# A change to a kernel

A Trainium2 kernel in raw Bass. Each change is traced through the code before it is run; then its result is given, and at the end why.

## The inputs

The reference program's inputs, by name, type and shape:

~~~text
L0_attn_x: float32 [4, 1024, 128]
L0_attn_W_qkv_v: float32 [32, 128]
L0_attn_W_qkv_u: float32 [384, 32]
L0_attn_W_o_v: float32 [32, 128]
L0_attn_W_o_u: float32 [128, 32]
L0_ffn_gate_w1: float32 [128, 128]
L0_ffn_gate_b1: float32 [128]
L0_ffn_gate_w2: float32 [8, 128]
L0_ffn_gate_b2: float32 [8]
L0_ffn_W1: float32 [512, 128]
L0_ffn_b1: float32 [512]
L0_ffn_W2: float32 [128, 512]
L0_ffn_b2: float32 [128]
L0_ffn_TW1: float32 [8, 512, 128]
L0_ffn_Tb1: float32 [8, 512]
L0_ffn_TW2: float32 [8, 128, 512]
L0_ffn_Tb2: float32 [8, 128]
L1_attn_Wq: float32 [128, 128]
L1_attn_Wk: float32 [128, 128]
L1_attn_Wv: float32 [128, 128]
L1_ffn_Wqkv: float32 [6, 128, 3072]
L1_ffn_q_scale: float32 [6, 64]
L1_ffn_k_scale: float32 [6, 64]
L1_ffn_Wo: float32 [6, 1024, 128]
L1_ffn_ln_g: float32 [6, 128]
L1_ffn_ln_b: float32 [6, 128]
L1_ffn_W1: float32 [6, 128, 682]
L1_ffn_b1: float32 [6, 682]
L1_ffn_W2: float32 [6, 341, 128]
L1_ffn_b2: float32 [6, 128]
~~~

## The kernel

This version passes the check below. Parts that the changes do not touch are left out, as marked.

~~~python
from contextlib import ExitStack
import concourse.bass as bass
import numpy as np
from concourse import mybir
F32 = mybir.dt.float32
BF16 = mybir.dt.bfloat16
ALU = mybir.AluOpType
ACT = mybir.ActivationFunctionType
AX_X = mybir.AxisListType.X
P = 128
BATCH, SEQ, DIM = 4, 1024, 128
TOKENS = BATCH * SEQ
TILES = TOKENS // P
TPB = SEQ // P
CH = 512
CHUNKS = TOKENS // CH
HEADS = 16
HD = DIM // HEADS
RANK = 32
FF, EXPERTS = 512, 8
DEPTH, DH, WIN = 6, 64, 32
# ... lines 22 to 29 left out
GH = 4
GROUPS = BATCH * HEADS // GH
SM_SCALE = 1.0 / float(np.sqrt(np.float32(HD)))
FIRST = 1
def ds(start, n):
    return bass.ds(start, n)
def semaphores(nc, ctx, tag):
# ... lines 37 to 40 left out
    def sem(name, start=FIRST):
        taken.append(nc.alloc_semaphore(f"{tag}_{name}"))
        if start:
            nc.sync.sem_inc(taken[-1], start)
        return taken[-1]
    ctx.callback(clear)
    return sem
def layer_norm_pe(nc, pe, stat, ones, resid, sq, ln, n):
    pe.wait_ge(ln["resid"], n + 1 + FIRST)
    nc.tensor.matmul(stat[:, 0, :], ones[:, :], resid[:, :], start=True, stop=True).then_inc(ln["mean"], 1)
    pe.wait_ge(ln["sq"], n + 1 + FIRST)
    nc.tensor.matmul(stat[:, 1, :], ones[:, :], sq[:, :], start=True, stop=True).then_inc(ln["var"], 1)
def layer_norm_act(nc, act, stat, sd, eps, ln, n):
    act.wait_ge(ln["var"], n + 1 + FIRST)
    act.wait_ge(ln["inv"], n + FIRST)
    nc.scalar.activation(sd[:, :], stat[:, 1, :], ACT.Sqrt, bias=eps[:, 0:1]).then_inc(ln["sd"], 1)
def layer_norm_dve(nc, dve, stat, resid, sq, sd, out, ln, n):
    dve.wait_ge(ln["mean"], n + 1 + FIRST)
    nc.vector.tensor_tensor(resid[:, :], resid[:, :], stat[:, 0, :], ALU.subtract).then_inc(ln["cent"], 1)
    dve.wait_ge(ln["cent"], n + 1 + FIRST)
    nc.vector.tensor_tensor(sq[:, :], resid[:, :], resid[:, :], ALU.mult).then_inc(ln["sq"], 1)
    dve.wait_ge(ln["sd"], n + 1 + FIRST)
    nc.vector.reciprocal(sd[:, :], sd[:, :]).then_inc(ln["inv"], 1)
    dve.wait_ge(ln["inv"], n + 1 + FIRST)
    nc.vector.tensor_tensor(out, resid[:, :], sd[:, :], ALU.mult).then_inc(ln["out"], 1)
def build(nc, A, out_dram):
    with ExitStack() as whole:
        def keep(name, shape, dt=F32):
            return whole.enter_context(nc.sbuf_tensor(name, shape, dt))
        XT = keep("XT", [P, TOKENS])
# ... lines 71 to 76 stand in the diff
        with ExitStack() as ctx:
            loaded = semaphores(nc, ctx, "s0")("loaded", 0)
            with nc.Block() as block:
                @block.sync
# ... lines 81 to 87 stand in the diff
                    nc.vector.memset(eps[:, :], EPS)
        with ExitStack() as ctx:
            vals = ctx.enter_context(nc.sbuf_tensor("a1_vals", [P, TILES, HEADS, HD + 1], F32))
# ... lines 91 to 107 stand in the diff
            return ctx.enter_context(nc.sbuf_tensor(f"{tag}p_{name}", shape, dt))
        sem = semaphores(nc, ctx, f"{tag}p")
        KD = RANK if low_rank else DIM
        wdown = sb("wdown", [DIM, RANK])
        w = sb("w", [KD, 3 * DIM])
        src = sb("src", [KD, CH])
        part = sb("part", [P, 2, 3, CH], BF16)
        rest = sb("rest", [P, 2, 2, CH])
        p_src = ctx.enter_context(nc.psum_tensor(f"{tag}p_psrc", [P, CH], F32))
        p_qk = ctx.enter_context(nc.psum_tensor(f"{tag}p_pqk", [P, 2, CH], F32))
        p_v = ctx.enter_context(nc.psum_tensor(f"{tag}p_pv", [P, 4, DIM], F32))
        weights, down, src_ready = sem("weights", 0), sem("down"), sem("src_ready")
        projected, first, rest1 = sem("projected"), sem("first"), sem("rest1")
        second, third, v_ready, v_kept = sem("second"), sem("third"), sem("v_ready"), sem("v_kept")
        stored = [sem("q_stored", 0), sem("k_stored", 0)]
        with nc.Block() as block:
            @block.sync
            def _(sp):
                if low_rank:
                    sp.dma_start(wdown[:, :], A["qkv_down"]).then_inc(weights, 16)
                    sp.dma_start(w[:, :], A["qkv_up"]).then_inc(weights, 16)
                else:
                    sp.dma_start(w[:, 0:DIM], A["wq"]).then_inc(weights, 16)
                    sp.dma_start(w[:, DIM:2 * DIM], A["wk"]).then_inc(weights, 16)
                    sp.dma_start(w[:, 2 * DIM:3 * DIM], A["wv"]).then_inc(weights, 16)
                for c in range(CHUNKS):
# ... lines 134 to 142 left out
            def _(pe):
                pe.wait_ge(weights, 32 if low_rank else 48)
                with pe.Fori(0, CHUNKS) as c:
# ... lines 146 to 155 left out
                    for t in range(4):
                        mm = nc.tensor.matmul(p_v[:, t, :], src[:, t * P:(t + 1) * P],
# ... lines 158 to 160 left out
            def _(act):
                with act.Fori(0, CHUNKS) as c:
                    if low_rank:
                        act.wait_ge(down, c + 1 + FIRST)
                        act.wait_ge(v_ready, c + FIRST)
                        nc.scalar.copy(src[:, :], p_src[0:RANK, :]).then_inc(src_ready, 1)
                    else:
                        act.wait_ge(v_ready, c + FIRST)
                        nc.scalar.copy(src[:, :], XT[:, ds(c * CH + X0, CH)]).then_inc(src_ready, 1)
                    act.wait_ge(v_ready, c + 1 + FIRST)
                    nc.scalar.copy(vals[:, ds(c * 4, 4), :, 0:HD],
                                   p_v[:, :, :].rearrange("p t (h d) -> p t h d", h=HEADS)).then_inc(v_kept, 1)
# ... lines 173 to 191 left out
def attention(nc, A, tag, vals, attn, q_parts, k_parts, ident, causal):
    PAIRED, BUFS = 2, 3
    with ExitStack() as ctx:
        def sb(name, shape, dt=F32):
            return ctx.enter_context(nc.sbuf_tensor(f"{tag}_{name}", shape, dt))
        sem = semaphores(nc, ctx, f"{tag}")
        QS = sb("QS", [P, BUFS, GH, SEQ], BF16)
        KS = sb("KS", [P, BUFS, GH, SEQ], BF16)
# ... lines 200 to 255 left out
        with nc.Block() as block:
# ... lines 257 to 273 left out
                def copy(g, b):
                    src = vals[:, ds(g // 4 * TPB, TPB), ds(g % 4 * GH, GH), :]
                    nc.gpsimd.tensor_copy(V[b][:, :, :, 0:HD + 1], src).then_inc(v_ready, 1)
# ... lines 277 to 359 left out
            def _(pe):
# ... lines 361 to 496 left out
                dst = turned(use)
                for t in range(4):
                    mm = nc.tensor.transpose(dst[:, t, :, :].rearrange("p h d -> p (h d)"),
# ... lines 500 to 502 left out
            def _(act):
# ... lines 504 to 510 left out
                def keep_out(u, before):
                    act.wait_ge(weighted, before + 1 + FIRST)
                    act.wait_ge(o_turned, u + 1 + FIRST)
                    nc.scalar.copy(osum[:, :], p_o[:, :]).then_inc(o_kept, 1)
                def step(s, g, b):
# ... lines 516 to 518 left out
                    for pair in range(PAIRED):
# ... lines 520 to 526 left out
                        nc.scalar.activation(probs[:, s % 2, 2 * pair:2 * pair + 2, c0:CH],
                                             p_s[:, pair, :, c0:CH], ACT.Exp,
                                             scale=SM_SCALE).then_inc(exped, 1)
                act.wait_ge(ones_set, 1 + FIRST)
                rows_of(0, 0)
                for s in range(NS):
                    step(s, 0, 0)
                with act.Fori(0, (GROUPS - 1) // BUFS) as i:
                    for b in range(BUFS):
                        for s in range(NS):
# ... lines 537 to 561 stand in the diff
                def _(sp):
                    sp.dma_start(wdown[:, :], A["o_down"]).then_inc(weights, 16)
# ... lines 564 to 725 stand in the diff
    PPB = SEQ // PAIR
    PAIRS = DEPTH * PPL
    BCOLS = SEQ + 1
    KCH = [(0, P), (P, 2 * P), (2 * P, DI)]
    QH = 4
    with ExitStack() as ctx:
        def sb(name, shape, dt=F32):
            return ctx.enter_context(nc.sbuf_tensor(f"w_{name}", shape, dt))
        sem = semaphores(nc, ctx, "w")
# ... lines 735 to 737 left out
        wo = sb("wo", [P, INNER // P, DIM])
        w1 = sb("w1", [P, 2 * DI])
        w2 = sb("w2", [P, 3, DIM])
        vecs = sb("vecs", [P, 10])
        scales = sb("scales", [P, DEPTH * 4])
        rot = sb("rot", [P, 4, SEQ])
# ... lines 744 to 746 left out
        center = sb("center", [P, P])
# ... lines 748 to 754 left out
        sq = sb("sq", [P, 8, 2, PAIR])
# ... lines 756 to 775 left out
        V = sb("V", [P, 2, INNER])
# ... lines 777 to 781 left out
        rs0 = sb("rs0", [P, PAIR])
        rsh = sb("rsh", [P, PAIR])
        gl = sb("gl", [P, 3, PAIR])
        hid = sb("hid", [P, 3, PAIR])
        p_a = ctx.enter_context(nc.psum_tensor("w_pa", [P, 4, CH], F32))
        p_r = [ctx.enter_context(nc.psum_tensor(f"w_pr{j}", [P, 2, PAIR], F32)) for j in range(3)]
        p_c = ctx.enter_context(nc.psum_tensor("w_pc", [P, 2, PAIR], F32))
        UNIT_BANK = (p_r[2], p_r[0], p_r[1], p_r[2], p_r[0], p_r[1], p_r[2], p_r[0])
        N2_BANK = p_r[1]
        T_BANK = p_r[2]
        F_BANK = (p_r[0], p_r[1], p_r[2])
        RK_BANK = (p_r[0], p_r[1], p_r[2], p_r[0])
# ... lines 794 to 817 left out
        with nc.Block() as block:
# ... lines 819 to 1077 left out
                def centre(m):
                    pe.wait_ge(S["x1"], m + 1 + FIRST)
                    nc.tensor.matmul(p_c[:, 1, :], center[:, :], x1[:, 0:PAIR], start=True,
                                     stop=True).then_inc(S["cx"], 1)
                def variance(m):
                    pe.wait_ge(S["xsq"], m + 1 + FIRST)
                    nc.tensor.matmul(p_c[:, 0, :], ones[:, :], xsq[:, :], start=True, stop=True).then_inc(S["var"], 1)
# ... lines 1085 to 1159 left out
                def square(u, m):
                    act.wait_ge(S[f"read{u}"], m + 1 + FIRST)
                    if u == 0:
                        act.wait_ge(S["n2"], m + FIRST)
                    nc.scalar.square(sq[:, u, :, :], UNIT_BANK[u][:, :, :]).then_inc(S[f"sq{u}"], 1)
# ... lines 1165 to 1193 left out
                def gelu(m):
                    nc.scalar.preload_act_table(ACT.Gelu)
                    act.wait_ge(S["vecs"], m // PPL * 16 + 16)
                    act.wait_ge(S["hid"], m + FIRST)
                    for k in range(3):
                        act.wait_ge(S["f1" if k == 2 else "f0"], m + 1 + FIRST)
                        n = KCH[k][1] - KCH[k][0]
                        op = nc.scalar.activation(gl[0:n, k, :], F_BANK[k // 2][0:n, k % 2, :], ACT.Gelu,
                                                  bias=vecs[0:n, 7 + k:8 + k])
                        if k:
                            op.then_inc(S[("gl01", "gl")[k - 1]], 1)
# ... lines 1205 to 1272 left out
            def _(dve):
# ... lines 1274 to 1414 left out
                def turn(n, attend, finish, late, early):
# ... lines 1416 to 1450 left out
                    if finish:
                        gate(n - 2)
                    if late:
                        scale_k(n)
                    if finish:
                        second_residual(n - 2)
                    if early:
                        for u in range(4):
                            products(u, n + 1)
                for u in range(4):
                    products(u, 0)
                turn(0, False, False, True, True)
                turn(1, True, False, True, True)
                with nc.Fori(0, PAIRS - 4, engines=bass.OrderedEngineSet([dve.engine]), hint_back_edge=True) as i:
                    turn(i + 2, True, True, True, True)
                turn(PAIRS - 2, True, True, True, True)
# ... lines 1467 to 1507 stand in the diff
    k, q = np.arange(P)[:, None], np.arange(P)[None, :]
    causal = np.stack([ident, np.where(q > k, f32(NEG), f32(0)), np.where(k > q, f32(NEG), f32(0))], 1).astype(f32)
    r = np.arange(P) % WIN
    c = np.arange(WIN)
    before = np.where(c[None, :] < r[:, None], f32(-1e30), f32(0))
    own = np.where(c[None, :] > r[:, None], f32(-1e30), f32(0))
    pairs = SEQ // (2 * P)
    wmask = np.zeros((P, pairs, 2, 4, 2, WIN), f32)
    wmask[:, :, :, :, 0] = before[:, None, None, None]
    wmask[:, :, :, :, 1] = own[:, None, None, None]
    wmask[0:WIN, 0, 0, :, 0] = f32(-1e30)
    wmask = wmask.reshape(P, 8, 2 * P)
    notfirst = np.ones((P, pairs), f32)
    notfirst[:, 0] = 0
    center = (ident - f32(1.0 / DIM)).astype(f32)
# ... lines 1523 to 1531 left out
    half = np.arange(0, DH, 2, dtype=f32)
    inv_freq = (f32(1.0) / f32(10000.0) ** (half / f32(DH))).astype(f32)
    t = np.arange(SEQ, dtype=f32)
    freqs = (t[:, None] * inv_freq[None, :]).astype(f32)
    base = ((half + f32(0.4 * DH)) / f32(1.4 * DH)).astype(f32)
    power = ((t - SEQ // 2) / f32(WIN // 2)).astype(f32)
    scale = (base[None, :] ** power[:, None]).astype(f32)
    cos, sin = np.cos(freqs).astype(f32), np.sin(freqs).astype(f32)
    inv = f32(1.0) / scale
# ... lines 1541 to 1571 left out
    experts = np.stack([ffn(i["L0_ffn_TW1"][e], i["L0_ffn_TW2"][e], i["L0_ffn_Tb1"][e], i["L0_ffn_Tb2"][e])
                        for e in range(EXPERTS)], 1)
# ... lines 1574 to 1598 left out
    A = {k[3:]: nc.dram_tensor(k, v.shape, mybir.dt.from_np(v.dtype), kind="ExternalInput").ap()
         for k, v in arrays.items()}
    out = nc.dram_tensor("out_dram", (DIM, TOKENS), F32, kind="ExternalOutput").ap()
# ... lines 1602 to 1604 left out
~~~

## The check

Each version is built for the chip and then run in the instruction-level simulator with its race detector on. The run must end, and the outputs must be finite and agree with the reference within bounds. A version can fail by a data race, a semaphore race, a deadlock, NaN or inf, wrong values, a read of memory that it has not written, or a refusal by the build. The simulator fills memory that was never written with NaN and refuses most reads of bytes that still belong to an earlier tile.

## Change 1, to the kernel above

~~~diff
--- before.py
+++ after.py
@@ -71,6 +71,7 @@
         X0 = 0
         ident = keep("ident", [P, P])
         ones = keep("ones", [P, P])
+        center = keep("center", [P, P])
         eps = keep("eps", [P, 1])
         q_parts = nc.dram_tensor("q_parts", [BATCH * P, PARTS, SEQ], BF16, kind="Internal").ap()
         k_parts = nc.dram_tensor("k_parts", [BATCH * P, PARTS, SEQ], BF16, kind="Internal").ap()
@@ -81,7 +82,8 @@
                 def _(sp):
                     sp.dma_start(XT[:, X0:X0 + TOKENS], A["x"]).then_inc(loaded, 16)
                     sp.dma_start(ident[:, :], A["c_ident"]).then_inc(loaded, 16)
-                    sp.wait_ge(loaded, 32)
+                    sp.dma_start(center[:, :], A["c_center"]).then_inc(loaded, 16)
+                    sp.wait_ge(loaded, 48)
                 @block.vector
                 def _(dve):
                     nc.vector.memset(ones[:, :], 1.0 / DIM)
@@ -91,17 +93,17 @@
             attn = ctx.enter_context(nc.sbuf_tensor("a1_attn", [P, TILES, DIM], F32))
             project(nc, A, "a1", XT, X0, vals, q_parts, k_parts, low_rank=True)
             attention(nc, A, "a1", vals, attn, q_parts, k_parts, ident, causal=False)
-            finish(nc, A, "a1", XT, X0, attn, ident, ones, eps, low_rank=True)
-        expert_ffn(nc, A, XT, X0, ones, eps)
+            finish(nc, A, "a1", XT, X0, attn, ident, center, ones, eps, low_rank=True)
+        expert_ffn(nc, A, XT, X0, center, ones, eps)
         with ExitStack() as ctx:
             vals = ctx.enter_context(nc.sbuf_tensor("a2_vals", [P, TILES, HEADS, HD + 1], F32))
             attn = ctx.enter_context(nc.sbuf_tensor("a2_attn", [P, TILES, DIM], F32))
             project(nc, A, "a2", XT, X0, vals, q_parts, k_parts, low_rank=False)
             attention(nc, A, "a2", vals, attn, q_parts, k_parts, ident, causal=True)
-            finish(nc, A, "a2", XT, X0, attn, ident, ones, eps, low_rank=False)
+            finish(nc, A, "a2", XT, X0, attn, ident, center, ones, eps, low_rank=False)
         XS = keep("XS", [P, BATCH * (SEQ + 1)])
         windowed(nc, A, XT, ident, ones, eps, XS)
-        last_norm(nc, XT, XS, ones, eps, out_dram)
+        last_norm(nc, XT, XS, center, ones, eps, out_dram)
 def project(nc, A, tag, XT, X0, vals, q_parts, k_parts, low_rank):
     with ExitStack() as ctx:
         def sb(name, shape, dt=F32):
@@ -537,25 +539,30 @@
                             step(s, i * BUFS + (b + 1), (b + 1) % BUFS)
                 keep_out(GROUPS * 2 - 1, GROUPS * NS)
                 act.wait_ge(m_stored, (GROUPS + 1) * 48)
-def finish(nc, A, tag, XT, X0, attn, ident, ones, eps, low_rank):
+def finish(nc, A, tag, XT, X0, attn, ident, center, ones, eps, low_rank):
     with ExitStack() as ctx:
         def sb(name, shape, dt=F32):
             return ctx.enter_context(nc.sbuf_tensor(f"{tag}f_{name}", shape, dt))
+        def ps(name, shape):
+            return ctx.enter_context(nc.psum_tensor(f"{tag}f_{name}", shape, F32))
         sem = semaphores(nc, ctx, f"{tag}f")
-        stage = sb("stage", [P, CH])
-        turned = sb("turned", [P, CH])
-        low = sb("low", [RANK, CH])
+        turned = sb("turned", [P, 2, CH])
+        low = sb("low", [RANK, 2, CH])
         wdown = sb("wdown", [DIM, RANK])
         wup = sb("wup", [RANK, DIM])
-        resid, sq, sd = sb("resid", [P, CH]), sb("sq", [P, CH]), sb("sd", [P, CH])
-        p_t = ctx.enter_context(nc.psum_tensor(f"{tag}f_pt", [P, CH], F32))
-        p_low = ctx.enter_context(nc.psum_tensor(f"{tag}f_plow", [P, CH], F32))
-        p_y = ctx.enter_context(nc.psum_tensor(f"{tag}f_py", [P, CH], F32))
-        stat = ctx.enter_context(nc.psum_tensor(f"{tag}f_stat", [P, 2, CH], F32))
-        ln = {k: sem(f"ln_{k}") for k in ("resid", "mean", "sq", "var", "sd", "inv", "cent", "out")}
-        weights, staged, t_done, t_kept, low_done, low_kept, y_done = (
-            sem("weights", 0), sem("staged"), sem("t_done"), sem("t_kept"), sem("low_done"), sem("low_kept"),
-            sem("y_done"))
+        resid = sb("resid", [P, 2, CH])
+        sq = sb("sq", [P, 2, CH])
+        rs0 = sb("rs0", [P, 2, CH])
+        rsh = sb("rsh", [P, 2, CH])
+        p_t, p_low, p_y = ps("pt", [P, CH]), ps("plow", [P, CH]), ps("py", [P, CH])
+        p_c, p_v = ps("pc", [P, 2, CH]), ps("pv", [P, 2, CH])
+        weights = sem("weights", 0)
+        t_done, t_kept, low_done, low_kept, y_done = (
+            sem("t_done"), sem("t_kept"), sem("low_done"), sem("low_kept"), sem("y_done"))
+        summed, centred, squared, varied, logged, rooted = (
+            sem("summed"), sem("centred"), sem("squared"), sem("varied"), sem("logged"), sem("rooted"))
+        scaled, halved, times, placed = sem("scaled"), sem("halved"), sem("times"), sem("placed")
+        UP, CEN, VAR = (2, 3, 4) if low_rank else (0, 1, 2)
         with nc.Block() as block:
             if low_rank:
                 @block.sync
@@ -564,162 +571,312 @@
                     sp.dma_start(wup[:, :], A["o_up"]).then_inc(weights, 16)
             @block.tensor
             def _(pe):
+                def turn(c):
+                    pe.wait_ge(t_kept if low_rank else summed, c + FIRST)
+                    for t in range(4):
+                        mm = nc.tensor.transpose(p_t[:, t * P:(t + 1) * P], attn[:, c * 4 + t, :], ident[:, :])
+                    mm.then_inc(t_done, 1)
+                def down(c):
+                    pe.wait_ge(t_kept, c + 1 + FIRST)
+                    pe.wait_ge(low_kept, c + FIRST)
+                    nc.tensor.matmul(p_low[0:RANK, :], wdown[:, :], turned[:, c % 2, :], start=True,
+                                     stop=True).then_inc(low_done, 1)
+                def up(c):
+                    pe.wait_ge(low_kept, c + 1 + FIRST)
+                    pe.wait_ge(summed, c + FIRST)
+                    nc.tensor.matmul(p_y[:, :], wup[:, :], low[:, c % 2, :], start=True,
+                                     stop=True).then_inc(y_done, 1)
+                def centre(c):
+                    pe.wait_ge(summed, c + 1 + FIRST)
+                    if c >= 2:
+                        pe.wait_ge(times, c - 1 + FIRST)
+                    nc.tensor.matmul(p_c[:, c % 2, :], center[:, :], resid[:, c % 2, :], start=True,
+                                     stop=True).then_inc(centred, 1)
+                def variance(c):
+                    pe.wait_ge(squared, c + 1 + FIRST)
+                    if c >= 2:
+                        pe.wait_ge(scaled, c - 1 + FIRST)
+                    nc.tensor.matmul(p_v[:, c % 2, :], ones[:, :], sq[:, c % 2, :], start=True,
+                                     stop=True).then_inc(varied, 1)
                 if low_rank:
                     pe.wait_ge(weights, 32)
-                with pe.Fori(0, CHUNKS) as c:
-                    pe.wait_ge(staged, c + 1 + FIRST)
-                    pe.wait_ge(ln["resid"], c + FIRST)
-                    for t in range(4):
-                        mm = nc.tensor.transpose(p_t[:, t * P:(t + 1) * P], stage[:, t * P:(t + 1) * P],
-                                                 ident[:, :])
-                    mm.then_inc(t_done, 1)
+                for tick in range(CHUNKS + VAR):
+                    if tick - VAR >= 0:
+                        variance(tick - VAR)
+                    if 0 <= tick - CEN < CHUNKS:
+                        centre(tick - CEN)
                     if low_rank:
-                        pe.wait_ge(t_kept, c + 1 + FIRST)
-                        nc.tensor.matmul(p_low[0:RANK, :], wdown[:, :], turned[:, :], start=True,
-                                         stop=True).then_inc(low_done, 1)
-                        pe.wait_ge(low_kept, c + 1 + FIRST)
-                        nc.tensor.matmul(p_y[:, :], wup[:, :], low[:, :], start=True,
-                                         stop=True).then_inc(y_done, 1)
-                    layer_norm_pe(nc, pe, stat, ones, resid, sq, ln, c)
+                        if 0 <= tick - UP < CHUNKS:
+                            up(tick - UP)
+                        if 0 <= tick - 1 < CHUNKS:
+                            down(tick - 1)
+                    if tick < CHUNKS:
+                        turn(tick)
             @block.scalar
             def _(act):
-                with act.Fori(0, CHUNKS) as c:
+                nc.scalar.preload_act_table_set("natural_log_exp_and_others")
+                def keep_turned(c):
+                    act.wait_ge(t_done, c + 1 + FIRST)
+                    if c >= 2:
+                        act.wait_ge(low_done, c - 1 + FIRST)
+                    nc.scalar.copy(turned[:, c % 2, :], p_t[:, :]).then_inc(t_kept, 1)
+                def keep_low(c):
+                    act.wait_ge(low_done, c + 1 + FIRST)
+                    if c >= 2:
+                        act.wait_ge(y_done, c - 1 + FIRST)
+                    nc.scalar.copy(low[:, c % 2, :], p_low[0:RANK, :]).then_inc(low_kept, 1)
+                def square(c):
+                    act.wait_ge(centred, c + 1 + FIRST)
+                    if c >= 2:
+                        act.wait_ge(placed, c - 1 + FIRST)
+                    nc.scalar.square(sq[:, c % 2, :], p_c[:, c % 2, :]).then_inc(squared, 1)
+                def root(c):
+                    act.wait_ge(varied, c + 1 + FIRST)
+                    if c >= 2:
+                        act.wait_ge(placed, c - 1 + FIRST)
+                    nc.scalar.activation(rs0[:, c % 2, :], p_v[:, c % 2, :], ACT.Ln,
+                                         bias=eps[:, 0:1]).then_inc(logged, 1)
+                    act.wait_ge(logged, c + 1 + FIRST)
+                    nc.scalar.activation(rs0[:, c % 2, :], rs0[:, c % 2, :], ACT.Exp,
+                                         scale=-0.5).then_inc(rooted, 1)
+                for tick in range(CHUNKS + VAR):
+                    if tick - VAR >= 0:
+                        root(tick - VAR)
+                    if 0 <= tick - CEN < CHUNKS:
+                        square(tick - CEN)
                     if low_rank:
-                        act.wait_ge(t_done, c + 1 + FIRST)
-                        nc.scalar.copy(turned[:, :], p_t[:, :]).then_inc(t_kept, 1)
-                        act.wait_ge(low_done, c + 1 + FIRST)
-                        nc.scalar.copy(low[:, :], p_low[0:RANK, :]).then_inc(low_kept, 1)
-                    layer_norm_act(nc, act, stat, sd, eps, ln, c)
+                        if 0 <= tick - 1 < CHUNKS:
+                            keep_low(tick - 1)
+                        if tick < CHUNKS:
+                            keep_turned(tick)
             @block.vector
             def _(dve):
-                with dve.Fori(0, CHUNKS) as c:
-                    dve.wait_ge(t_done, c + FIRST)
-                    nc.vector.tensor_copy(stage[:, :],
-                                          attn[:, ds(c * 4, 4), :].rearrange("p t d -> p (t d)")).then_inc(staged, 1)
+                def add(c):
                     dve.wait_ge(y_done if low_rank else t_done, c + 1 + FIRST)
-                    dve.wait_ge(ln["out"], c + FIRST)
-                    x = XT[:, ds(c * CH + X0, CH)]
-                    nc.vector.tensor_tensor(resid[:, :], x, (p_y if low_rank else p_t)[:, :],
-                                            ALU.add).then_inc(ln["resid"], 1)
-                    layer_norm_dve(nc, dve, stat, resid, sq, sd, x, ln, c)
-def expert_ffn(nc, A, XT, X0, ones, eps):
+                    if c >= 2:
+                        dve.wait_ge(centred, c - 1 + FIRST)
+                    nc.vector.tensor_tensor(resid[:, c % 2, :], XT[:, X0 + c * CH:X0 + (c + 1) * CH],
+                                            (p_y if low_rank else p_t)[:, :], ALU.add).then_inc(summed, 1)
+                def normalise(c):
+                    dve.wait_ge(rooted, c + 1 + FIRST)
+                    nc.vector.scalar_tensor_tensor(rsh[:, c % 2, :], p_v[:, c % 2, :], eps[:, 0:1], rs0[:, c % 2, :],
+                                                   ALU.add, ALU.mult).then_inc(scaled, 1)
+                    dve.wait_ge(squared, c + 1 + FIRST)
+                    nc.vector.tensor_tensor(sq[:, c % 2, :], p_c[:, c % 2, :], rs0[:, c % 2, :],
+                                            ALU.mult).then_inc(times, 1)
+                    dve.wait_ge(scaled, c + 1 + FIRST)
+                    nc.vector.scalar_tensor_tensor(rsh[:, c % 2, :], rsh[:, c % 2, :], -0.5, rs0[:, c % 2, :],
+                                                   ALU.mult, ALU.mult).then_inc(halved, 1)
+                    dve.wait_ge(times, c + 1 + FIRST)
+                    dve.wait_ge(halved, c + 1 + FIRST)
+                    nc.vector.scalar_tensor_tensor(XT[:, X0 + c * CH:X0 + (c + 1) * CH], rsh[:, c % 2, :], 1.5,
+                                                   sq[:, c % 2, :], ALU.add, ALU.mult).then_inc(placed, 1)
+                for tick in range(CHUNKS + VAR):
+                    if 0 <= tick - UP < CHUNKS:
+                        add(tick - UP)
+                    if tick - VAR >= 0:
+                        normalise(tick - VAR)
+def expert_ffn(nc, A, XT, X0, center, ones, eps):
     WC = 2 * FF + FF // P + 1
     B1, B2 = 2 * FF, 2 * FF + FF // P
+    HALVES = 2 * BATCH
     with ExitStack() as ctx:
         def sb(name, shape, dt=F32):
             return ctx.enter_context(nc.sbuf_tensor(f"ffn_{name}", shape, dt))
         sem = semaphores(nc, ctx, "ffn")
         base = sb("base", [P, WC])
         experts = sb("experts", [P, EXPERTS, WC])
-        merged = sb("merged", [P, WC])
+        merged = sb("merged", [P, 2, WC])
         gw1 = sb("gw1", [P, DIM])
         gb1 = sb("gb1", [P, 1])
         gw2 = sb("gw2", [P, EXPERTS])
         gb2 = sb("gb2", [P, EXPERTS])
-        xb = sb("xb", [P, SEQ])
         hid = sb("hid", [P, CH])
-        hsum = sb("hsum", [P, 2])
-        hmean = sb("hmean", [P, P])
-        htot = sb("htot", [P, 1])
-        gate = sb("gate", [P, EXPERTS])
-        u = sb("u", [P, 4, CH])
-        resid, sq, sd = sb("resid", [P, CH]), sb("sq", [P, CH]), sb("sd", [P, CH])
-        p_h = ctx.enter_context(nc.psum_tensor("ffn_ph", [P, CH], F32))
-        p_g = ctx.enter_context(nc.psum_tensor("ffn_pg", [P, CH], F32))
+        hsum = sb("hsum", [P, BATCH, 2])
+        hmean = sb("hmean", [P, BATCH, P])
+        htot = sb("htot", [P, BATCH])
+        gate = sb("gate", [P, BATCH, EXPERTS])
+        u = sb("u", [P, 2, 4, CH])
+        resid = sb("resid", [P, 2, CH])
+        sq = sb("sq", [P, 2, CH])
+        rs0 = sb("rs0", [P, 2, CH])
+        rsh = sb("rsh", [P, 2, CH])
         p_u = ctx.enter_context(nc.psum_tensor("ffn_pu", [P, 2, CH], F32))
-        p_y = ctx.enter_context(nc.psum_tensor("ffn_py", [P, CH], F32))
-        stat = ctx.enter_context(nc.psum_tensor("ffn_stat", [P, 2, CH], F32))
-        ln = {k: sem(f"ln_{k}") for k in ("resid", "mean", "sq", "var", "sd", "inv", "cent", "out")}
-        weights, x_in, h_done, h_sum, h_tot, h_mean, g_done, gated, merged_s = (
-            sem("weights", 0), sem("x_in"), sem("h_done"), sem("h_sum"), sem("h_tot"), sem("h_mean"),
-            sem("g_done"), sem("gated"), sem("merged"))
+        p_y = ctx.enter_context(nc.psum_tensor("ffn_py", [P, 2, CH], F32))
+        p_c = ctx.enter_context(nc.psum_tensor("ffn_pc", [P, 2, CH], F32))
+        p_v = ctx.enter_context(nc.psum_tensor("ffn_pv", [P, 2, CH], F32))
+        weights, expert_in = sem("weights", 0), sem("expert_in", 0)
+        h_done, h_sum, h_tot, h_mean, g_done, gated, merged_s = (
+            sem("h_done"), sem("h_sum"), sem("h_tot"), sem("h_mean"), sem("g_done"), sem("gated"), sem("merged"))
         u_done, u_kept, y_done = sem("u_done"), sem("u_kept"), sem("y_done")
+        summed, centred, squared, varied, logged, rooted = (
+            sem("summed"), sem("centred"), sem("squared"), sem("varied"), sem("logged"), sem("rooted"))
+        scaled, halved, times, placed = sem("scaled"), sem("halved"), sem("times"), sem("placed")
+        def x_of(q):
+            return XT[:, X0 + q * CH:X0 + (q + 1) * CH]
         with nc.Block() as block:
             @block.sync
             def _(sp):
-                for dst, name in ((gw1, "gate_w1"), (gb1, "gate_b1"), (gw2, "gate_w2"), (gb2, "gate_b2"),
-                                  (base, "ffn_base")):
+                for dst, name in ((gw1, "gate_w1"), (gb1, "gate_b1"), (gw2, "gate_w2"), (gb2, "gate_b2")):
                     sp.dma_start(dst[:, :], A[name]).then_inc(weights, 16)
-                sp.dma_start(experts[:, :, :], A["ffn_experts"]).then_inc(weights, 16)
+                sp.dma_start(base[:, :], A["ffn_base"]).then_inc(expert_in, 16)
+                sp.dma_start(experts[:, :, :], A["ffn_experts"]).then_inc(expert_in, 16)
             @block.tensor
             def _(pe):
-                pe.wait_ge(weights, 96)
-                with pe.Fori(0, BATCH) as b:
-                    for half in range(2):
-                        if half:
-                            pe.wait_ge(h_sum, b * 2 + 1 + FIRST)
-                        else:
-                            pe.wait_ge(h_sum, b * 2 + FIRST)
-                            pe.wait_ge(x_in, b + 1 + FIRST)
-                        nc.tensor.matmul(p_h[:, :], gw1[:, :], xb[:, half * CH:(half + 1) * CH],
-                                         start=True, stop=True).then_inc(h_done, 1)
+                def up(q):
+                    b = q // 2
+                    if q % 2 == 0:
+                        pe.wait_ge(merged_s, (b + 1) * EXPERTS + FIRST)
+                    for f in range(4):
+                        n = q * 4 + f
+                        if n >= 2:
+                            pe.wait_ge(u_kept, n - 1 + FIRST)
+                        nc.tensor.matmul(p_u[:, f % 2, :], merged[:, b % 2, f * P:(f + 1) * P], x_of(q),
+                                         start=True, stop=True).then_inc(u_done, 1)
+                def down(q):
+                    b = q // 2
+                    pe.wait_ge(u_kept, q * 4 + 4 + FIRST)
+                    if q >= 2:
+                        pe.wait_ge(summed, q - 1 + FIRST)
+                    for f in range(4):
+                        mm = nc.tensor.matmul(p_y[:, q % 2, :], merged[:, b % 2, FF + f * P:FF + (f + 1) * P],
+                                              u[:, q % 2, f, :], start=f == 0, stop=f == 3)
+                    mm.then_inc(y_done, 1)
+                def centre(q):
+                    pe.wait_ge(summed, q + 1 + FIRST)
+                    if q >= 2:
+                        pe.wait_ge(times, q - 1 + FIRST)
+                    nc.tensor.matmul(p_c[:, q % 2, :], center[:, :], resid[:, q % 2, :], start=True,
+                                     stop=True).then_inc(centred, 1)
+                def variance(q):
+                    pe.wait_ge(squared, q + 1 + FIRST)
+                    if q >= 2:
+                        pe.wait_ge(scaled, q - 1 + FIRST)
+                    nc.tensor.matmul(p_v[:, q % 2, :], ones[:, :], sq[:, q % 2, :], start=True,
+                                     stop=True).then_inc(varied, 1)
+                pe.wait_ge(weights, 64)
+                for q in range(HALVES):
+                    if q >= 2:
+                        pe.wait_ge(h_sum, q - 1 + FIRST)
+                    nc.tensor.matmul(p_u[:, q % 2, :], gw1[:, :], x_of(q), start=True, stop=True).then_inc(h_done, 1)
+                for b in range(BATCH):
                     pe.wait_ge(h_mean, b + 1 + FIRST)
-                    nc.tensor.matmul(p_g[:, 0:EXPERTS], hmean[:, :], gw2[:, :], start=True,
-                                     stop=True).then_inc(g_done, 1)
-                    pe.wait_ge(merged_s, b * (EXPERTS + 0) + EXPERTS + FIRST)
-                    for half in range(2):
-                        for f in range(4):
-                            back = half * 4 + f - 1
-                            if back >= 0:
-                                pe.wait_ge(u_kept, b * 8 + back + FIRST)
-                            else:
-                                pe.wait_ge(u_kept, b * 8 + FIRST)
-                            nc.tensor.matmul(p_u[:, f % 2, :], merged[:, f * P:(f + 1) * P],
-                                             xb[:, half * CH:(half + 1) * CH], start=True,
-                                             stop=True).then_inc(u_done, 1)
-                        pe.wait_ge(u_kept, b * 8 + (half * 4 + 4) + FIRST)
-                        pe.wait_ge(ln["resid"], b * 2 + half + FIRST)
-                        for f in range(4):
-                            mm = nc.tensor.matmul(p_y[:, :], merged[:, FF + f * P:FF + (f + 1) * P],
-                                                  u[:, f, :], start=f == 0, stop=f == 3)
-                        mm.then_inc(y_done, 1)
-                        layer_norm_pe(nc, pe, stat, ones, resid, sq, ln, b * 2 + half)
+                    nc.tensor.matmul(p_y[:, b % 2, b // 2 * EXPERTS:(b // 2 + 1) * EXPERTS], hmean[:, b, :], gw2[:, :],
+                                     start=True, stop=True).then_inc(g_done, 1)
+                pe.wait_ge(gated, BATCH + FIRST)
+                for b in range(BATCH + 1):
+                    if b < BATCH:
+                        up(2 * b)
+                        up(2 * b + 1)
+                    if b:
+                        variance(2 * b - 2)
+                        variance(2 * b - 1)
+                    if b < BATCH:
+                        down(2 * b)
+                        down(2 * b + 1)
+                        centre(2 * b)
+                        centre(2 * b + 1)
             @block.scalar
             def _(act):
-                act.wait_ge(weights, 96)
-                with act.Fori(0, BATCH) as b:
-                    for half in range(2):
-                        act.wait_ge(h_done, b * 2 + (half + 1) + FIRST)
-                        act.wait_ge(h_tot, b + FIRST)
-                        act.wait_ge(h_sum, b * 2 + half + FIRST)
-                        nc.scalar.activation(hid[:, :], p_h[:, :], ACT.Relu, bias=gb1[:, 0:1],
-                                             accum_out=hsum[:, half:half + 1]).then_inc(h_sum, 1)
-                    for half in range(2):
-                        for f in range(4):
-                            act.wait_ge(u_done, b * 8 + (half * 4 + f + 1) + FIRST)
-                            act.wait_ge(y_done, b * 2 + half + FIRST)
-                            nc.scalar.activation(u[:, f, :], p_u[:, f % 2, :], ACT.Gelu_apprx_tanh,
-                                                 bias=merged[:, B1 + f:B1 + f + 1]).then_inc(u_kept, 1)
-                        layer_norm_act(nc, act, stat, sd, eps, ln, b * 2 + half)
+                def gelu(q):
+                    b = q // 2
+                    for f in range(4):
+                        act.wait_ge(u_done, q * 4 + f + 1 + FIRST)
+                        if q >= 2 and f == 0:
+                            act.wait_ge(y_done, q - 1 + FIRST)
+                        nc.scalar.activation(u[:, q % 2, f, :], p_u[:, f % 2, :], ACT.Gelu_apprx_tanh,
+                                             bias=merged[:, b % 2, B1 + f:B1 + f + 1]).then_inc(u_kept, 1)
+                def square(q):
+                    act.wait_ge(centred, q + 1 + FIRST)
+                    if q >= 2:
+                        act.wait_ge(placed, q - 1 + FIRST)
+                    nc.scalar.square(sq[:, q % 2, :], p_c[:, q % 2, :]).then_inc(squared, 1)
+                def root(q):
+                    act.wait_ge(varied, q + 1 + FIRST)
+                    if q >= 2:
+                        act.wait_ge(placed, q - 1 + FIRST)
+                    nc.scalar.activation(rs0[:, q % 2, :], p_v[:, q % 2, :], ACT.Ln,
+                                         bias=eps[:, 0:1]).then_inc(logged, 1)
+                    act.wait_ge(logged, q + 1 + FIRST)
+                    nc.scalar.activation(rs0[:, q % 2, :], rs0[:, q % 2, :], ACT.Exp,
+                                         scale=-0.5).then_inc(rooted, 1)
+                act.wait_ge(weights, 64)
+                for q in range(HALVES):
+                    act.wait_ge(h_done, q + 1 + FIRST)
+                    if q:
+                        act.wait_ge(h_sum, q + FIRST)
+                    nc.scalar.activation(hid[:, :], p_u[:, q % 2, :], ACT.Relu, bias=gb1[:, 0:1],
+                                         accum_out=hsum[:, q // 2, q % 2:q % 2 + 1]).then_inc(h_sum, 1)
+                for b in range(BATCH + 1):
+                    if b < BATCH:
+                        nc.scalar.preload_act_table(ACT.Gelu_apprx_tanh)
+                        gelu(2 * b)
+                        gelu(2 * b + 1)
+                    if b:
+                        nc.scalar.preload_act_table_set("natural_log_exp_and_others")
+                        root(2 * b - 2)
+                        root(2 * b - 1)
+                    if b < BATCH:
+                        square(2 * b)
+                        square(2 * b + 1)
             @block.vector
             def _(dve):
-                dve.wait_ge(weights, 96)
-                with dve.Fori(0, BATCH) as b:
-                    dve.wait_ge(u_done, b * 8 + FIRST)
-                    nc.vector.tensor_copy(xb[:, :], XT[:, ds(b * SEQ + X0, SEQ)]).then_inc(x_in, 1)
-                    dve.wait_ge(h_sum, b * 2 + 2 + FIRST)
-                    nc.vector.reduce_sum(htot[:, :], hsum[:, :], AX_X).then_inc(h_tot, 1)
-                    dve.wait_ge(h_tot, b + 1 + FIRST)
-                    nc.vector.tensor_scalar(hmean[:, :], ones[:, :], htot[:, 0:1], float(DIM) / SEQ, ALU.mult,
-                                            ALU.mult).then_inc(h_mean, 1)
-                    dve.wait_ge(g_done, b + 1 + FIRST)
-                    nc.vector.tensor_tensor(gate[:, :], p_g[:, 0:EXPERTS], gb2[:, :], ALU.add).then_inc(gated, 1)
-                    dve.wait_ge(gated, b + 1 + FIRST)
-                    dve.wait_ge(ln["out"], b * 2 + FIRST)
+                def merge(b):
+                    if b >= 2:
+                        dve.wait_ge(y_done, 2 * b - 2 + FIRST)
+                        dve.wait_ge(summed, 2 * b - 2 + FIRST)
                     for e in range(EXPERTS):
                         if e:
                             dve.wait_ge(merged_s, b * EXPERTS + e + FIRST)
                         nc.vector.scalar_tensor_tensor(
-                            merged[:, :], experts[:, e, :], gate[:, e:e + 1],
-                            (base if e == 0 else merged)[:, :], ALU.mult, ALU.add).then_inc(merged_s, 1)
-                    for half in range(2):
-                        dve.wait_ge(y_done, b * 2 + (half + 1) + FIRST)
-                        dve.wait_ge(ln["out"], b * 2 + half + FIRST)
-                        nc.vector.scalar_tensor_tensor(
-                            resid[:, :], p_y[:, :], merged[:, B2:B2 + 1], xb[:, half * CH:(half + 1) * CH],
-                            ALU.add, ALU.add).then_inc(ln["resid"], 1)
-                        layer_norm_dve(nc, dve, stat, resid, sq, sd, XT[:, ds(b * SEQ + (X0 + half * CH), CH)],
-                                       ln, b * 2 + half)
+                            merged[:, b % 2, :], experts[:, e, :], gate[:, b, e:e + 1],
+                            base[:, :] if e == 0 else merged[:, b % 2, :], ALU.mult, ALU.add).then_inc(merged_s, 1)
+                def add(q):
+                    b = q // 2
+                    dve.wait_ge(y_done, q + 1 + FIRST)
+                    if q >= 2:
+                        dve.wait_ge(centred, q - 1 + FIRST)
+                    nc.vector.scalar_tensor_tensor(
+                        resid[:, q % 2, :], p_y[:, q % 2, :], merged[:, b % 2, B2:B2 + 1], x_of(q),
+                        ALU.add, ALU.add).then_inc(summed, 1)
+                def normalise(q):
+                    dve.wait_ge(rooted, q + 1 + FIRST)
+                    nc.vector.scalar_tensor_tensor(rsh[:, q % 2, :], p_v[:, q % 2, :], eps[:, 0:1], rs0[:, q % 2, :],
+                                                   ALU.add, ALU.mult).then_inc(scaled, 1)
+                    dve.wait_ge(squared, q + 1 + FIRST)
+                    nc.vector.tensor_tensor(sq[:, q % 2, :], p_c[:, q % 2, :], rs0[:, q % 2, :],
+                                            ALU.mult).then_inc(times, 1)
+                    dve.wait_ge(scaled, q + 1 + FIRST)
+                    nc.vector.scalar_tensor_tensor(rsh[:, q % 2, :], rsh[:, q % 2, :], -0.5, rs0[:, q % 2, :],
+                                                   ALU.mult, ALU.mult).then_inc(halved, 1)
+                    dve.wait_ge(times, q + 1 + FIRST)
+                    dve.wait_ge(halved, q + 1 + FIRST)
+                    nc.vector.scalar_tensor_tensor(x_of(q), rsh[:, q % 2, :], 1.5,
+                                                   sq[:, q % 2, :], ALU.add, ALU.mult).then_inc(placed, 1)
+                dve.wait_ge(weights, 64)
+                for b in range(BATCH):
+                    dve.wait_ge(h_sum, 2 * b + 2 + FIRST)
+                    nc.vector.reduce_sum(htot[:, b:b + 1], hsum[:, b, :], AX_X).then_inc(h_tot, 1)
+                    dve.wait_ge(h_tot, b + 1 + FIRST)
+                    nc.vector.tensor_scalar(hmean[:, b, :], ones[:, :], htot[:, b:b + 1], float(DIM) / SEQ, ALU.mult,
+                                            ALU.mult).then_inc(h_mean, 1)
+                for b in range(BATCH):
+                    dve.wait_ge(g_done, BATCH + FIRST)
+                    nc.vector.tensor_tensor(gate[:, b, :], p_y[:, b % 2, b // 2 * EXPERTS:(b // 2 + 1) * EXPERTS],
+                                            gb2[:, :], ALU.add).then_inc(gated, 1)
+                dve.wait_ge(gated, BATCH + FIRST)
+                dve.wait_ge(expert_in, 32)
+                merge(0)
+                merge(1)
+                for b in range(BATCH + 1):
+                    if b:
+                        normalise(2 * b - 2)
+                        normalise(2 * b - 1)
+                    if b < BATCH:
+                        add(2 * b)
+                        add(2 * b + 1)
+                    if b + 2 < BATCH:
+                        merge(b + 2)
 def windowed(nc, A, XT, ident, ones, eps, XS):
     PAIR = 2 * P
     PPL = TOKENS // PAIR
@@ -1467,41 +1624,97 @@
                 turn(PAIRS - 1, True, True, True, False)
                 turn(PAIRS, True, True, False, False)
                 turn(PAIRS + 1, False, True, False, False)
-def last_norm(nc, XT, XS, ones, eps, out_dram):
+def last_norm(nc, XT, XS, center, ones, eps, out_dram):
     with ExitStack() as ctx:
         def sb(name, shape, dt=F32):
             return ctx.enter_context(nc.sbuf_tensor(f"last_{name}", shape, dt))
         sem = semaphores(nc, ctx, "last")
-        resid, sq, sd = sb("resid", [P, CH]), sb("sq", [P, CH]), sb("sd", [P, CH])
-        stat = ctx.enter_context(nc.psum_tensor("last_stat", [P, 2, CH], F32))
-        ln = {k: sem(f"ln_{k}") for k in ("resid", "mean", "sq", "var", "sd", "inv", "cent", "out")}
+        resid = sb("resid", [P, 2, CH])
+        sq = sb("sq", [P, 2, CH])
+        rs0 = sb("rs0", [P, 2, CH])
+        rsh = sb("rsh", [P, 2, CH])
+        p_c = ctx.enter_context(nc.psum_tensor("last_pc", [P, 2, CH], F32))
+        p_v = ctx.enter_context(nc.psum_tensor("last_pv", [P, 2, CH], F32))
+        summed, centred, squared, varied, logged, rooted = (
+            sem("summed"), sem("centred"), sem("squared"), sem("varied"), sem("logged"), sem("rooted"))
+        scaled, halved, times, placed = sem("scaled"), sem("halved"), sem("times"), sem("placed")
         stored = sem("stored", 0)
         with nc.Block() as block:
             @block.sync
             def _(sp):
                 for c in range(CHUNKS):
-                    sp.wait_ge(ln["out"], c + 1 + FIRST)
+                    sp.wait_ge(placed, c + 1 + FIRST)
                     sp.dma_start(out_dram[:, c * CH:(c + 1) * CH],
                                  XT[:, c * CH:(c + 1) * CH]).then_inc(stored, 16)
                 sp.wait_ge(stored, CHUNKS * 16)
+            @block.gpsimd
+            def _(pool):
+                for c in range(CHUNKS):
+                    if c >= 2:
+                        pool.wait_ge(centred, c - 1 + FIRST)
+                    lo = c * CH + c // 2
+                    nc.gpsimd.tensor_tensor(resid[0:64, c % 2, :], XS[0:64, lo:lo + CH],
+                                            XT[0:64, c * CH:(c + 1) * CH], ALU.add)
+                    nc.gpsimd.tensor_tensor(resid[64:128, c % 2, :], XS[64:128, lo + 1:lo + 1 + CH],
+                                            XT[64:128, c * CH:(c + 1) * CH], ALU.add).then_inc(summed, 1)
             @block.tensor
             def _(pe):
-                with pe.Fori(0, CHUNKS) as c:
-                    layer_norm_pe(nc, pe, stat, ones, resid, sq, ln, c)
+                def centre(c):
+                    pe.wait_ge(summed, c + 1 + FIRST)
+                    if c >= 2:
+                        pe.wait_ge(times, c - 1 + FIRST)
+                    nc.tensor.matmul(p_c[:, c % 2, :], center[:, :], resid[:, c % 2, :], start=True,
+                                     stop=True).then_inc(centred, 1)
+                def variance(c):
+                    pe.wait_ge(squared, c + 1 + FIRST)
+                    if c >= 2:
+                        pe.wait_ge(scaled, c - 1 + FIRST)
+                    nc.tensor.matmul(p_v[:, c % 2, :], ones[:, :], sq[:, c % 2, :], start=True,
+                                     stop=True).then_inc(varied, 1)
+                for tick in range(CHUNKS + 1):
+                    if tick:
+                        variance(tick - 1)
+                    if tick < CHUNKS:
+                        centre(tick)
             @block.scalar
             def _(act):
-                with act.Fori(0, CHUNKS) as c:
-                    layer_norm_act(nc, act, stat, sd, eps, ln, c)
+                def square(c):
+                    act.wait_ge(centred, c + 1 + FIRST)
+                    if c >= 2:
+                        act.wait_ge(placed, c - 1 + FIRST)
+                    nc.scalar.square(sq[:, c % 2, :], p_c[:, c % 2, :]).then_inc(squared, 1)
+                def root(c):
+                    act.wait_ge(varied, c + 1 + FIRST)
+                    if c >= 2:
+                        act.wait_ge(placed, c - 1 + FIRST)
+                    nc.scalar.activation(rs0[:, c % 2, :], p_v[:, c % 2, :], ACT.Ln,
+                                         bias=eps[:, 0:1]).then_inc(logged, 1)
+                    act.wait_ge(logged, c + 1 + FIRST)
+                    nc.scalar.activation(rs0[:, c % 2, :], rs0[:, c % 2, :], ACT.Exp,
+                                         scale=-0.5).then_inc(rooted, 1)
+                for tick in range(CHUNKS + 1):
+                    if tick < CHUNKS:
+                        square(tick)
+                    if tick:
+                        root(tick - 1)
             @block.vector
             def _(dve):
-                with dve.Fori(0, CHUNKS) as c:
-                    dve.wait_ge(ln["out"], c + FIRST)
-                    lo = c * CH + c // 2
-                    nc.vector.tensor_tensor(resid[0:64, :], XS[0:64, ds(lo, CH)],
-                                            XT[0:64, ds(c * CH, CH)], ALU.add)
-                    nc.vector.tensor_tensor(resid[64:128, :], XS[64:128, ds(lo + 1, CH)],
-                                            XT[64:128, ds(c * CH, CH)], ALU.add).then_inc(ln["resid"], 1)
-                    layer_norm_dve(nc, dve, stat, resid, sq, sd, XT[:, ds(c * CH, CH)], ln, c)
+                def normalise(c):
+                    dve.wait_ge(rooted, c + 1 + FIRST)
+                    nc.vector.scalar_tensor_tensor(rsh[:, c % 2, :], p_v[:, c % 2, :], eps[:, 0:1], rs0[:, c % 2, :],
+                                                   ALU.add, ALU.mult).then_inc(scaled, 1)
+                    dve.wait_ge(squared, c + 1 + FIRST)
+                    nc.vector.tensor_tensor(sq[:, c % 2, :], p_c[:, c % 2, :], rs0[:, c % 2, :],
+                                            ALU.mult).then_inc(times, 1)
+                    dve.wait_ge(scaled, c + 1 + FIRST)
+                    nc.vector.scalar_tensor_tensor(rsh[:, c % 2, :], rsh[:, c % 2, :], -0.5, rs0[:, c % 2, :],
+                                                   ALU.mult, ALU.mult).then_inc(halved, 1)
+                    dve.wait_ge(times, c + 1 + FIRST)
+                    dve.wait_ge(halved, c + 1 + FIRST)
+                    nc.vector.scalar_tensor_tensor(XT[:, c * CH:(c + 1) * CH], rsh[:, c % 2, :], 1.5,
+                                                   sq[:, c % 2, :], ALU.add, ALU.mult).then_inc(placed, 1)
+                for c in range(CHUNKS):
+                    normalise(c)
 def shape_constants():
     f32 = np.float32
     ident = np.eye(P, dtype=f32)
~~~

### Trace

1. The diff, in order.
- Top level: adds `center` [P,P], a third DMA on `loaded`, a wait of 48, and new arguments for `finish`, `expert_ffn` and `last_norm`.
- `finish`: drops `stage`; two slots for `turned`, `low`, `resid`, `sq`, `rs0`, `rsh`; PSUM `p_t`, `p_low`, `p_y`, `p_c`, `p_v`; unrolled ticks; rsqrt by Ln/Exp plus a Newton step.
- `expert_ffn`: drops `xb`; two slots of `merged` and `u`; PSUM `p_u`, `p_y`, `p_c`, `p_v` of two banks each; the gate moves to the front.
- `last_norm`: the residual add moves to GpSimd; same norm chain, two slots.

2. Setup. `center` is written by a DMA and `sp.wait_ge(loaded, 48)` covers three increments of 16 before the block ends. The constant is `(ident - f32(1.0 / DIM))`, symmetric, so its use as the stationary operand gives x minus its mean. The line that puts it in A as `c_center` is left out.

3. PSUM size. One [P,2,CH] fp32 tensor takes two 2 KiB banks. `finish` uses 3 + 2 + 2 = 7, `expert_ffn` 8, `last_norm` 4. SBUF in `expert_ffn` is about 32.9 KB for experts, 16 KiB for `u`, 16 KiB for the norm buffers and 16 KiB for XT, far below the limit. The permanent growth seen by `windowed` is 512 bytes; its total cannot be formed.

4. Does `finish` hang with low rank (UP 2, CEN 3, VAR 4)? Tick 0: PE turn(0), ACT keep_turned(0). Tick 1: down(0) wants `t_kept` 2; turn(1) wants `t_kept` 2; ACT keep_low(0). Tick 2: up(0) wants `low_kept` 2; DVE add(0) wants `y_done` 2. Tick 3: centre(0) wants `summed` 2, then ACT square(0). Tick 4: variance(0) wants `squared` 2, then root(0), normalise(0). Middle, tick 7: variance(3) wants `scaled` 3, from normalise(1) at DVE tick 5; centre(4) wants `times` 4, from normalise(2) at DVE tick 6; square(4) wants `placed` 4, also normalise(2). Each comes from an earlier tick. Last tick 11 runs variance(7), root(7), normalise(7) only. No cycle.

5. Without low rank (0, 1, 2): turn(c) waits `summed, c + FIRST`, so add(c-1) has read `p_t`. At tick 5, centre(4) wants `times` 4, normalise(2) at DVE tick 4; DVE tick 4 begins with add(4), which needs turn(4) at PE tick 4, behind variance(2) and centre(3). Those need square(2) and add(3), both earlier. It closes.

6. Are the slots of `finish` reused too soon? `turned` slot c is rewritten after `low_done, c - 1 + FIRST`, so down(c-2) is complete; `low` after `y_done`; `resid` after `centred`; `p_low` after `low_kept`; `p_y` after `summed`. `sq` has three users: square writes, variance reads, DVE overwrites with p_c·rs0. The overwrite follows `rooted`, which follows `varied`. The next square waits for `placed, c - 1 + FIRST`. `rs0` and `rsh` hang on the same wait in root.

7. Bank conflicts in the norm? ACT reads `p_c` in square; DVE reads it after `squared`; centre(c+2) waits for `times`. ACT reads `p_v` in Ln; DVE reads it after `rooted`; variance(c+2) waits for `scaled`. The Trainium skill's PSUM page makes bank by quadrant the collision unit, and no bank has two unordered engines here.

8. Same-engine hazards on DVE and ACT: Exp waits `logged`, the in-place `rsh` step waits `scaled`, and the final one waits both `times` and `halved`. The arithmetic is (1.5 − 0.5(v+eps)·rs0²)·rs0·p_c, a correct Newton step. Each DVE op has at most one PSUM tensor.

9. `expert_ffn` gate. PE writes `p_u[:, q % 2]` for q = 0..7, with `h_sum, q - 1 + FIRST` from q = 2. Relu chains on `h_sum`. reduce_sum for b = 3 wants `h_sum` 9, eight increments plus one. PE writes gate columns: b = 2 reuses bank 0 at columns 8 to 15 with start set. Does that destroy b = 0? The PSUM page says the flag clears bits and leaves data, and nothing accumulates. DVE waits for `g_done` 5, all four, before reading; PE waits for `gated` 5 before down.

10. Expert loop. up(0) wants `merged_s` 9; n = 2 wants `u_kept` 2, gelu 0. gelu(2) wants `y_done` 2, down(0). At b = 1, DVE normalise(0) wants root(0), behind gelu(2) and gelu(3) on ACT; these need up(2), up(3), hence merge(1), issued before the loop. At b = 2, normalise(2) needs ups of batch 2, hence merge(2), issued in DVE iteration 0. merge(2) waits `y_done` 3: downs 0 and 1, the last readers of slot 0 on PE; the gelu bias reads precede those through `u_kept`. Last pass b = 4 runs variance, root and normalise of 6 and 7. No cycle and no early overwrite.

11. x_of(q) is now read in place by PE and overwritten by normalise(q). up(q) → `u_done` → `u_kept` → down → `y_done` → add → centre → root → normalise orders them. The add's read precedes too.

12. `last_norm`. GpSimd issues two adds, partitions 0–63 and 64–127, and only the second has `.then_inc(summed, 1)`. Can centre read the first half early? The GPSIMD page says an instruction completes only when all eight cores signal, and each core takes the queue in FIFO order, so cores 0–3 reach the second after their share of the first. Their write drain across the two instructions is not stated outright, so a small doubt stays. Neither add reads the other's output. XS bound: c = 7, lo = 3587, end 4100 = 4 × 1025. Operands are SBUF only.

13. `last_norm` ticks: centre(c) wants `times` c, normalise(c-2), which needs root(c-2), ACT tick c-1. square(c) comes before root(c-1), and needs centre(c) and normalise(c-2). The store waits `placed`. XT reads by GpSimd precede the write through `summed`.

14. Weighing: no race, cycle or wrong index was found on the printed lines. The riskiest access is centre's read of `resid[0:64]`, closed by the all-core completion of the add that increments `summed`. Residual doubts are that one, the 512 bytes in `windowed`, and `preload_act_table_set`. The forecast is a pass.

Verdict before the run: it passes the check (chance of passing: 79 in 100).

### Result

The version failed with a semaphore race.

~~~text
SemaphoreRace: Activation (I-9824) increments semaphore 111:a2f_rooted from 2 to 3 and is not ordered after DVE (I-9883)'s wait for it >= 2, which can be met by SP (I-9718) (incremented it to 1) and also by this update: on hardware the wait may pass after either.
~~~

## Trying a fix

DVE I-9883 is the `rooted >= 2` wait of normalise(0). It should count SP I-9718's starting increment and root(0)'s Exp; I-9824 is root(1)'s Exp, 2 to 3. Exp(1) follows Exp(0) on ACT, but neither follows the start: Exp(0) plus Exp(1) also make 2. Without low rank no DMA wait orders the engines after SP. The early waits use `t_done`, `summed`, `centred`, `squared`, `varied` and `logged`, all started before `rooted`; the change's `if c >= 2` guards skip the later-started ones. `placed` starts last, so a wait for its FIRST covers every start. On PE before turn(0), it reaches DVE through `t_done` and ACT through `centred`. last_norm has the same gap: Pool begins its chain with no wait, so it needs one too.

~~~diff
--- before.py
+++ after.py
@@ -601,4 +601,6 @@
                 if low_rank:
                     pe.wait_ge(weights, 32)
+                else:
+                    pe.wait_ge(placed, FIRST)
                 for tick in range(CHUNKS + VAR):
                     if tick - VAR >= 0:
@@ -1650,4 +1652,5 @@
             @block.gpsimd
             def _(pool):
+                pool.wait_ge(placed, FIRST)
                 for c in range(CHUNKS):
                     if c >= 2:
~~~

Both chains now begin after the last starting increment, so all later updates in them are ordered after every start. SP supplies `placed` before it needs anything, so no cycle arises, and DVE's first `placed` update follows the new wait. With low rank the weight DMAs already do this. No space is added. The remaining risk is a second fault in last_norm, such as its two Pool adds with one increment, or in left-out lines of `windowed`. Chance of passing: 86 in 100.

The patched version passed the check.

The run confirms that two added waits clear the reported race and that no other fault shows; the patched version was not run on a chip. It cures the fault by a real order: `turn(0)` and Pool's first add now follow the start of `placed`. It gives up only the chance to begin before that start. The Pool hunk was not tested alone, so the gap in `last_norm` stays likely, not proven.

## Why change 1 failed

The deciding rule here, from the message and the settled reading of waits, is that, with `>=` waits and increments of 1, an increment which a wait did not count must follow the wait, or every increment that it counted, SP's start included. Before the change `dve.wait_ge(t_done, c + FIRST)` covered the `ln` starts, `t_done` being allocated after them; in `last_norm`, `ln["out"]` did. The chip would likely be unharmed: SP adds only 1, so a value of c + 2 proves c + 1 roots.

The trace in hindsight. Step 9 counted a start ("eight increments plus one"), but no step asked when SP's starts land. Step 5 ran the a2 schedule from `turn(c) waits summed, c + FIRST` and closed; step 6 did the same for slots. Both took each counter to stand at 1 already and never asked what orders SP's increment before another engine's.

The printed `sem()`, the order of the `sem(...)` calls, and `if low_rank:` around SP's DMAs show it. In a1f `pe.wait_ge(weights, 32)` gives the order, and in `expert_ffn` the waits for 64 do.

Step 12 kept a doubt about `resid[0:64]`, and step 14 called it "closed" by the completion of the second add. The patched version leaves that as it was: the first add still has no increment, and the check accepted it. Step 14's "no race" was false.

To carry over. When a change lets a producer run ahead of a waiter on a semaphore that another engine also increments, such as a start at 1, check that each update the wait did not count follows the wait, or follows every increment that it counted, the start included. One early wait that covers the last start allocated is enough here, if every branch has one, including a branch that issues no weights DMA.
